# A change to a kernel

A Trainium2 kernel in Tile for eight cores. Each change is traced through the code before it is run; then its result is given, and at the end why.

## The inputs

From the reference program:

~~~python
kernel_name = 'mk_flamingo_gated_d2_seqx_r8_c36bc8'
~~~

The reference program's inputs, by name, type and shape, before any split over the cores:

~~~text
x: bfloat16 [8, 56, 128]
ctx_1024: bfloat16 [8, 1500, 128]
g_xattn: bfloat16 [2]
g_ffn: bfloat16 [2]
L0_xattn_Wq: bfloat16 [128, 128]
L0_xattn_bq: bfloat16 [128]
L0_xattn_Wk: bfloat16 [128, 128]
L0_xattn_bk: bfloat16 [128]
L0_xattn_Wv: bfloat16 [128, 128]
L0_xattn_bv: bfloat16 [128]
L0_xattn_Wo: bfloat16 [128, 128]
L0_xattn_bo: bfloat16 [128]
L0_ffn_Wr: bfloat16 [128, 8]
L0_ffn_W1: bfloat16 [8, 128, 512]
L0_ffn_b1: bfloat16 [8, 512]
L0_ffn_W2: bfloat16 [8, 512, 128]
L0_ffn_b2: bfloat16 [8, 128]
L1_xattn_Wk: bfloat16 [128, 128]
L1_xattn_Wv: bfloat16 [128, 128]
L1_xattn_bv: bfloat16 [128]
L1_xattn_Wq: bfloat16 [128, 128]
L1_xattn_bq: bfloat16 [128]
L1_xattn_Wo: bfloat16 [128, 128]
L1_xattn_bo: bfloat16 [128]
L1_ffn_w1: bfloat16 [512, 128]
L1_ffn_conv_w: bfloat16 [512, 1, 3]
L1_ffn_conv_b: bfloat16 [512]
L1_ffn_w2: bfloat16 [128, 512]
~~~

## The kernel

This version passes the check below. Lines that stand in the diff are not repeated here, as marked.

~~~python
import numpy as np
import ml_dtypes
import concourse.bass as bass
import concourse.tile as tile
from concourse import mybir
F32 = mybir.dt.float32
BF = mybir.dt.bfloat16
F16 = mybir.dt.float16
ALU = mybir.AluOpType
ACT = mybir.ActivationFunctionType
AX = mybir.AxisListType
S = 56
D = 128
H = 16
E = 8
NT = 12
KT = 125
NK = 1500
EPS = 1e-5
MAGIC = 12582912.0
LNEXP = "natural_log_exp_and_others"
def input_shard_spec():
    b = ("core_a", "core_b", "hbm")
    return {"x": (b, None, None), "ctx_1024": (b, None, None)}
def kernel(tc, ins, outs):
    nc = tc.nc
    V, A, G, T = nc.vector, nc.scalar, nc.gpsimd, nc.tensor
    out = outs[0]
    p = np.arange(128)
    cb = np.zeros((128, 128 + 448), np.float32)
    cb[:, 0:128] = np.arange(128)[None, :]
    diag = np.full((128, E, S), 99.0, np.float32)
    for t in range(S):
        diag[t, :, t] = np.arange(E)
    cb[:, 128:] = diag.reshape(128, -1)
    const_b = nc.inline_tensor(cb.astype(ml_dtypes.bfloat16), "const_b")
    with (
        tc.sbuf_pool(name="w", bufs=1) as wp,
# ... lines 39 to 45 stand in the diff
        def st(name, shape, dt=F32):
            return sp.tile(shape, dt, name=name)
        def mps(name, shape, dt=F32):
            return pm.tile(shape, dt, name=name, tag="m")
        sched = tc.manual_schedule()
        sched.__enter__()
        x_sb = W("x_sb", [S, D])
        ctx = W("ctx", [KT, NT, D])
        ctx_d = ins["ctx_1024"][0].rearrange("(p t) d -> p t d", t=NT)
        wq, wk, wv, wo = (W("w" + n, [D, D]) for n in "qkvo")
# ... lines 56 to 118 stand in the diff
            o, n, _ = ro[nm_]
# ... lines 120 to 148 stand in the diff
            A.activation(l[:], src, ACT.Ln, bias=epsc[0:S], scale=scale)
            r = st(name + "_r", [S, 1])
            A.activation(r[:], l[:], ACT.Exp, scale=-0.5)
            return r
        def stats(name, ap):
            b6 = st(name + "_b6", [S, 6])
            V.bn_stats(b6[:], ap)
# ... lines 156 to 214 stand in the diff
            for w in range(2):
                for i in range(4):
                    for j in range(4):
                        lw = (vvX[:, t, :] if w == 0 else onX[:])[:, 136 * i + 32 * j:136 * i + 32 * j + 32]
                        h = 4 * j + i
# ... lines 220 to 255 stand in the diff
        tg = W("tg", [128, 4], F32)
        A.activation(tg[:], tg_ps[:], ACT.Exp, scale=2.0)
# ... lines 258 to 266 stand in the diff
        bc2 = W("bc2", [128, 3])
        V.tensor_copy(bc2[:], bc2_ps[:])
        bvb = W("bvb", [128, 2, S])
        V.tensor_copy(bvb[:], bc2[:, 0:2].unsqueeze(2).to_broadcast([128, 2, S]))
        woX = W("woX", [D, 256])
        V.tensor_copy(woX[:, 0:128], wo[:])
        wst = W("wst", [D, 6], F32)
        V.bn_stats(wst[:], wo[:])
# ... lines 275 to 283 stand in the diff
        xr = W("xr", [S, 2, D], F32)
        V.scalar_tensor_tensor(xr[:, 0, :], c0_ps[:], tg[0:S, 0:1], x_sb[:], ALU.mult, ALU.add)
        xmv = stats("xr", xr[:, 0, :])
        V.tensor_scalar_sub(xr[:, 1, :], xr[:, 0, :], xmv[:, 0:1])
        wrs_ps = mps("wrs_ps", [128, E])
# ... lines 289 to 315 stand in the diff
        V.tensor_scalar(am[:], am_ps[:], 1.0 / 65536.0, 1e-5, ALU.mult, ALU.max)
        ws = W("ws", [128, 2], F32)
        V.reciprocal(ws[:], am[:])
        def ternary(name, src, k):
            a = W(name + "_a", [128, 512])
            b = W(name + "_b", [128, 512])
            V.tensor_scalar(a[:], src, ws[:, k:k + 1], 0.5, ALU.mult, ALU.is_gt)
            V.tensor_scalar(b[:], src, ws[:, k:k + 1], -0.5, ALU.mult, ALU.is_lt)
            t_ = W(name + "_t", [128, 512])
            V.tensor_tensor(t_[:], a[:], b[:], op=ALU.subtract)
            return t_
        t1 = ternary("t1", f1[:].rearrange("p c d -> p (c d)"), 0)
        cwf = W("cwf", [128, 4, 3], F32)
        V.tensor_scalar_mul(cwf[:], cw[:], am[:, 0:1])
        tks = []
        for k in range(3):
            tk = W("tk%d" % k, [128, 4, D])
# ... lines 333 to 572 stand in the diff
        xo = st("xo", [S, D], BF)
        V.scalar_tensor_tensor(xo[:], y2_ps[:], osc[:], x3[:], ALU.mult, ALU.add)
        sched.__exit__(None, None, None)
        every = W("every", [S, 8, D])
        with tc.collective(replica_groups=[list(range(8))], shared_outs=[every[:]], sems=1) as cc:
            (recv,) = cc.sems
            cc.remote_dma_broadcast_einops(every[:], xo[:], remote_sem=recv, repeat="R p f -> S p R f")
            cc.wait_inc(recv, 16, acquire=[every[:]])
        nc.sync.dma_start(out=out.rearrange("b s d -> s b d"), in_=every[:])
~~~

## The check

Each version is built for the chip and then run in the instruction-level simulator with its race detector on. The run must end, and the outputs must be finite and agree with the reference within bounds. A version can fail by a data race, a semaphore race, a deadlock, NaN or inf, wrong values, a read of memory that it has not written, or a refusal by the build. The simulator fills memory that was never written with NaN and refuses most reads of bytes that still belong to an earlier tile. Tile gives a tile its slot at its first write; tiles of one tag take their slots in the order in which the code first writes them, while other ready work may be reordered; a deadlock over slots is found when the kernel is built.

## Change 1, to the kernel above

~~~diff
--- before.py
+++ after.py
@@ -39,7 +39,7 @@
         tc.sbuf_pool(name="s", bufs=1) as sp,
         tc.psum_pool(name="psc", bufs=2) as psc,
         tc.psum_pool(name="pacc", bufs=1) as pacc,
-        tc.psum_pool(name="pm", bufs=2) as pm,
+        tc.psum_pool(name="pm", bufs=3) as pm,
     ):
         def W(name, shape, dt=BF):
             return wp.tile(shape, dt, name=name)
@@ -56,63 +56,42 @@
         cB = W("cB", [128, 576])
         dma = nc.sync.dma_start
         dma(out=x_sb[:], in_=ins["x"][0])
-        dma(out=ctx[:, 0:4, :], in_=ctx_d[:, 0:4, :])
+        dma(out=ctx[:, 0:2, :], in_=ctx_d[:, 0:2, :])
         dma(out=wk[:], in_=ins["L0_xattn_Wk"][:, :])
-        dma(out=ctx[:, 4:8, :], in_=ctx_d[:, 4:8, :])
         dma(out=wq[:], in_=ins["L0_xattn_Wq"][:, :])
-        dma(out=ctx[:, 8:12, :], in_=ctx_d[:, 8:12, :])
+        dma(out=ctx[:, 2:6, :], in_=ctx_d[:, 2:6, :])
         dma(out=wv[:], in_=ins["L0_xattn_Wv"][:, :])
+        dma(out=ctx[:, 6:12, :], in_=ctx_d[:, 6:12, :])
         dma(out=wo[:], in_=ins["L0_xattn_Wo"][:, :])
         wr = W("wr", [D, E])
         dma(out=wr[:], in_=ins["L0_ffn_Wr"][:, :])
         lwk, lwv, lwq, lwo = (W("l" + n, [D, D]) for n in ("wk", "wv", "wq", "wo"))
-        for t_, k_ in ((lwk, "Wk"), (lwq, "Wq"), (lwo, "Wo"), (lwv, "Wv")):
-            dma(out=t_[:], in_=ins["L1_xattn_" + k_][:, :])
-        dma(out=cB[:], in_=const_b[:, :])
         f1 = W("f1", [128, 4, D])
         f2 = W("f2", [D, 512])
         cw = W("cw", [128, 4, 3])
         dma(out=f1[:], in_=ins["L1_ffn_w1"].rearrange("(p c) d -> p c d", c=4))
         dma(out=f2[:], in_=ins["L1_ffn_w2"][:, :])
         dma(out=cw[:], in_=ins["L1_ffn_conv_w"].rearrange("(p c) o k -> p c (o k)", c=4))
-        b1 = W("b1", [128, 512])
-        b2 = W("b2", [128, D])
+        for t_, k_ in ((lwk, "Wk"), (lwq, "Wq"), (lwo, "Wo"), (lwv, "Wv")):
+            dma(out=t_[:], in_=ins["L1_xattn_" + k_][:, :])
+        dma(out=cB[:], in_=const_b[:, :])
         w1 = W("w1", [D, E, 512])
         w2 = W("w2", [128, E, 4, D])
         w1d = ins["L0_ffn_W1"].rearrange("e d f -> d e f")
         w2d = ins["L0_ffn_W2"].rearrange("e (p c) d -> p e c d", c=4)
-        ones_b = W("ones_b", [128, 128])
-        V.memset(ones_b[:], 1.0)
-        epsc = W("epsc", [128, 1], F32)
-        V.memset(epsc[:], EPS)
-        V.memset(b1[:], 0.0)
-        V.memset(b2[:], 0.0)
-        idb_t = W("idb", [128, 128])
-        G.affine_select(out=idb_t[:], in_=ones_b[:], pattern=[[-1, 128]], compare_op=ALU.is_equal,
-                        fill=0.0, base=0, channel_multiplier=1)
-        idb = idb_t[:]
-        rows = W("rows", [1, 6 * 128 + 512 + 4])
+        for i in range(4):
+            dma(out=w1[:, 2 * i:2 * i + 2], in_=w1d[:, 2 * i:2 * i + 2])
+        for i in range(4):
+            dma(out=w2[:, 2 * i:2 * i + 2], in_=w2d[:, 2 * i:2 * i + 2])
+        row_list = [
+            ("bq", "L0_xattn_bq", 128), ("gx", "g_xattn", 2), ("gf", "g_ffn", 2), ("bv", "L0_xattn_bv", 128),
+            ("bo", "L0_xattn_bo", 128), ("bv1", "L1_xattn_bv", 128), ("bq1", "L1_xattn_bq", 128),
+            ("bo1", "L1_xattn_bo", 128), ("cvb", "L1_ffn_conv_b", 512),
+        ]
+        rows = W("rows", [1, sum(n for _, _, n in row_list)])
         ro = {}
         off = 0
-        row_list = []
-        for nm_, key, n in [
-            ("bq", "L0_xattn_bq", 128), ("bk", "L0_xattn_bk", 128),
-            ("gx", "g_xattn", 2), ("gf", "g_ffn", 2), ("bv", "L0_xattn_bv", 128), ("bo", "L0_xattn_bo", 128),
-            ("bv1", "L1_xattn_bv", 128), ("bq1", "L1_xattn_bq", 128), ("bo1", "L1_xattn_bo", 128),
-            ("cvb", "L1_ffn_conv_b", 512),
-        ]:
-            if off + n > 6 * 128 + 516:
-                break
-            row_list.append((nm_, key, off, n))
-            off += n
-        rows = W("rows2", [1, off + 512])
-        off = 0
-        for nm_, key, n in [
-            ("bq", "L0_xattn_bq", 128), ("bk", "L0_xattn_bk", 128),
-            ("gx", "g_xattn", 2), ("gf", "g_ffn", 2), ("bv", "L0_xattn_bv", 128), ("bo", "L0_xattn_bo", 128),
-            ("bv1", "L1_xattn_bv", 128), ("bq1", "L1_xattn_bq", 128), ("bo1", "L1_xattn_bo", 128),
-            ("cvb", "L1_ffn_conv_b", 512),
-        ]:
+        for nm_, key, n in row_list:
             ro[nm_] = (off, n, key)
             off += n
         def row(nm_):
@@ -120,29 +99,64 @@
             return rows[0:1, o:o + n]
         def load_row(nm_, eng=G):
             eng.dma_start(out=row(nm_), in_=ins[ro[nm_][2]][:].unsqueeze(0))
+        ones_b = W("ones_b", [128, 128])
+        V.memset(ones_b[:], 1.0)
+        epsc = W("epsc", [128, 1], F32)
+        V.memset(epsc[:], EPS)
+        ctxT = W("ctxT", [D, 1504])
+        V.memset(ctxT[:, NK:1504], 0.0)
+        kT = W("kT", [D, 1504])
+        V.memset(kT[:, NK:1504], 0.0)
+        vvX = W("vvX", [KT, NT, 576])
+        onX = W("onX", [KT, 576])
+        V.memset(vvX[:, 0:2], 0.0)
+        V.memset(onX[:], 0.0)
+        V.memset(onX[:].rearrange("p (i x) -> p i x", x=144)[:, :, 0:128]
+                 .rearrange("p i (j y) -> p i j y", y=32)[:, :, :, 0:8], 1.0)
+        idb_t = W("idb", [128, 128])
+        G.affine_select(out=idb_t[:], in_=ones_b[:], pattern=[[-1, 128]], compare_op=ALU.is_equal,
+                        fill=0.0, base=0, channel_multiplier=1)
+        idb = idb_t[:]
         load_row("bq")
-        load_row("bk")
         hm0 = W("hm0", [128, H, S])
         G.affine_select(out=hm0[:], in_=ones_b[:, 0:1].unsqueeze(2).to_broadcast([128, H, S]), pattern=[[-8, H], [0, S]],
                         compare_op=ALU.is_ge, fill=0.0, base=0, channel_multiplier=1)
         hmask = W("hmask", [128, H, S])
         G.affine_select(out=hmask[:], in_=hm0[:], pattern=[[8, H], [0, S]],
                         compare_op=ALU.is_ge, fill=0.0, base=7, channel_multiplier=-1)
+        G.memset(vvX[:, 2:6].bitcast(F32), 0.0)
+        G.memset(vvX[:, 6:12].bitcast(F32), 0.0)
         for nm_ in ("gx", "gf", "bv", "bo", "bv1", "bq1", "bo1", "cvb"):
             load_row(nm_)
-        vvX = W("vvX", [KT, NT, 576])
-        G.memset(vvX[:], 0.0)
-        onX = W("onX", [KT, 576])
-        G.memset(onX[:], 0.0)
-        G.memset(onX[:].rearrange("p (i x) -> p i x", x=144)[:, :, 0:128]
-                 .rearrange("p i (j y) -> p i j y", y=32)[:, :, :, 0:8], 1.0)
         idf_t = W("idf", [128, 128], F32)
         G.tensor_copy(idf_t[:], idb)
         idf = idf_t[:]
         ones_f = W("ones_f", [128, 128], F32)
         G.memset(ones_f[:], 1.0)
+        b1 = W("b1", [128, 512])
+        b2 = W("b2", [128, D])
+        G.memset(b1[:], 0.0)
+        G.memset(b2[:], 0.0)
         G.dma_start(out=b1[0:E, :], in_=ins["L0_ffn_b1"][:, :])
         G.dma_start(out=b2[0:E, :], in_=ins["L0_ffn_b2"][:, :])
+        cmat = W("cmat", [128, 128])
+        G.tensor_scalar(cmat[:], idb, -1.0 / D, None, ALU.add)
+        oh = W("oh", [S, 128])
+        G.memset(oh[:], 0.0)
+        ohs = W("ohs", [S, 128])
+        G.memset(ohs[:], 0.0)
+        idh = W("idh", [S, S], F16)
+        G.tensor_copy(idh[:], idb[0:S, 0:S])
+        xqT = W("xqT", [D, 58], BF)
+        G.memset(xqT[:], 0.0)
+        xc3 = W("xc3", [S, 129], F32)
+        G.memset(xc3[:, 128:129], float(1e-5 * np.sqrt(EPS)))
+        am2 = W("am2", [S, 3], F32)
+        G.memset(am2[:, 2:3], 1e-5)
+        m15 = W("m15", [128, 1], F32)
+        G.memset(m15[:], -1536.0)
+        cvb = W("cvb_r", [1, 4, 128])
+        G.tensor_copy(cvb[:], row("cvb").rearrange("o (p c) -> o c p", c=4))
         A.preload_act_table_set(LNEXP)
         def rstd(name, src, scale):
             l = st(name + "_ln", [S, 1])
@@ -156,59 +170,73 @@
             mv = st(name + "_mv", [S, 2])
             V.bn_aggr(mv[:], b6[:])
             return mv
-        ctxT = W("ctxT", [D, 1504])
-        V.memset(ctxT[:, NK:1504], 0.0)
-        kT = W("kT", [D, 1504])
-        V.memset(kT[:, NK:1504], 0.0)
+        CK = [(0, 2), (2, 4), (6, 4), (10, 2)]
+        def ctx_t(c):
+            t0, n = CK[c]
+            cps = mps("ctxT_ps", [128, 4, 128], BF)
+            for j in range(n):
+                T.transpose(cps[:, j, 0:KT], ctx[:, t0 + j, :], idb[0:KT, 0:KT])
+            return cps
+        def ctx_ev(c, cps, cp):
+            t0, n = CK[c]
+            cp(ctxT[:, KT * t0:KT * (t0 + n)].rearrange("p (j k) -> p j k", j=n), cps[:, 0:n, 0:KT])
+        def k_proj(c):
+            t0, n = CK[c]
+            kps = mps("k_ps", [128, 500])
+            T.matmul(kps[:, 0:KT * n], wk[:], ctxT[:, KT * t0:KT * (t0 + n)], start=True, stop=True)
+            return kps
+        def k_ev(c, kps, cp):
+            t0, n = CK[c]
+            cp(kT[:, KT * t0:KT * (t0 + n)], kps[:, 0:KT * n])
+        def v_proj(c):
+            t0, n = CK[c]
+            vps = mps("v_ps", [128, 4, 128])
+            for j in range(n):
+                t = t0 + j
+                T.matmul(vps[:, j, :], ctxT[:, KT * t:KT * t + 128], wv[:], start=True, stop=True)
+            for j in range(n):
+                dst = (vvX[:, t0 + j, :].rearrange("p (i x) -> p i x", x=144)[:, :, 0:128]
+                       .rearrange("p i (j y) -> p i j y", y=32)[:, :, :, 0:8])
+                V.tensor_copy(dst, vps[0:KT, j, :].rearrange("p (j i y) -> p i j y", j=4, i=4))
         mv = stats("l1", x_sb[:])
         r0 = rstd("l1", mv[:, 1:2], 1.0)
-        bcol_ps = mps("bcol_ps", [128, 2])
-        T.matmul(bcol_ps[:, 0:1], row("bq"), ones_b[0:1, 0:1], start=True, stop=True)
-        T.matmul(bcol_ps[:, 1:2], row("bk"), ones_b[0:1, 0:1], start=True, stop=True)
-        def ctx_t(c):
-            cps = mps("ctxT_ps", [128, 4, 128], BF)
-            for j in range(4):
-                T.transpose(cps[:, j, 0:KT], ctx[:, 4 * c + j, :], idb[0:KT, 0:KT])
-            return cps
-        def k_proj(c):
-            kps = mps("k_ps", [128, 500])
-            T.matmul(kps[:], wk[:], ctxT[:, 500 * c:500 * c + 500], start=True, stop=True)
-            return kps
-        def ctxT_dst(c):
-            return ctxT[:, 500 * c:500 * c + 500].rearrange("p (j k) -> p j k", j=4)
         cps = ctx_t(0)
-        V.tensor_copy(ctxT_dst(0), cps[:, :, 0:KT])
-        bcol = W("bcol", [128, 2], F32)
-        V.tensor_copy(bcol[:], bcol_ps[:])
+        ctx_ev(0, cps, V.tensor_copy)
         xh = st("xh", [S, D], BF)
         V.tensor_scalar(xh[:], x_sb[:], mv[:, 0:1], r0[:], ALU.subtract, ALU.mult)
+        kps = k_proj(0)
+        k_ev(0, kps, A.copy)
         xhT_ps = mps("xhT_ps", [128, S], BF)
         T.transpose(xhT_ps[:], xh[:], idb[0:S, 0:S])
         xhT = st("xhT", [D, S], BF)
         V.tensor_copy(xhT[:], xhT_ps[:])
-        kps = k_proj(0)
-        A.activation(kT[:, 0:500], kps[:], ACT.Identity, bias=bcol[:, 1:2])
         qT_ps = mps("qT_ps", [128, S])
-        T.matmul(qT_ps[:], wq[:], xhT[:], start=True, stop=True)
+        T.matmul(qT_ps[:], row("bq"), ones_b[0:1, 0:S], start=True, stop=False)
+        T.matmul(qT_ps[:], wq[:], xhT[:], start=False, stop=True)
         qT = st("qT", [D, S], BF)
-        V.tensor_scalar(qT[:], qT_ps[:], bcol[:, 0:1], float(1.0 / np.sqrt(8.0)), ALU.add, ALU.mult)
+        V.tensor_copy(qT[:], qT_ps[:])
         qblk = st("qblk", [D, H, S], BF)
         for hh in range(2):
             V.tensor_tensor(qblk[:, 8 * hh:8 * hh + 8, :], qT[:].unsqueeze(1).to_broadcast([D, 8, S]),
                             hmask[:, 8 * hh:8 * hh + 8, :], op=ALU.mult)
         cps = ctx_t(1)
-        A.copy(ctxT_dst(1), cps[:, :, 0:KT])
+        ctx_ev(1, cps, A.copy)
         sc_t = {}
         pT_t = {}
         acc = pacc.tile([128, 2, S], F32, name="acc", tag="acc")
+        SC0 = float(1.0 / np.sqrt(8.0))
         def scores(t):
             sc = psc.tile([128, 2, 512], F32, name="sc", tag="sc")
             for hh in range(2):
                 T.matmul(sc[:, hh, 0:448], kT[:, KT * t:KT * t + 128], qblk[:, 8 * hh:8 * hh + 8, :], start=True, stop=True)
             sc_t[t] = sc
-        def expo(t):
-            pT = wp.tile([KT, H * S], BF, name="pT", tag="pT", bufs=4)
-            A.activation(pT[:].rearrange("p (a b) -> p a b", a=2), sc_t[t][0:KT, :, 0:448], ACT.Exp)
+        def expo(t, split=False):
+            pT = wp.tile([KT, H * S], BF, name="pT", tag="pT", bufs=5)
+            if split:
+                for hh in range(2):
+                    A.activation(pT[:, 448 * hh:448 * hh + 448], sc_t[t][0:KT, hh, 0:448], ACT.Exp, scale=SC0)
+            else:
+                A.activation(pT[:].rearrange("p (a b) -> p a b", a=2), sc_t[t][0:KT, :, 0:448], ACT.Exp, scale=SC0)
             pT_t[t] = pT
         def pv(t):
             pT = pT_t[t]
@@ -220,36 +248,38 @@
                         T.matmul(acc[32 * j:32 * j + 32, w, :], lw, pT[:, S * h:S * h + S],
                                  start=(t == 0 and w == 0 and i == 0), stop=(t == NT - 1 and i == 3),
                                  tile_position=(0, 32 * j), skip_group_check=True)
-        def v_proj(c):
-            vps = mps("v_ps", [128, 4, 128])
-            for j in range(4):
-                t = 4 * c + j
-                T.matmul(vps[:, j, :], ctxT[:, KT * t:KT * t + 128], wv[:], start=True, stop=True)
-            for j in range(4):
-                dst = (vvX[:, 4 * c + j, :].rearrange("p (i x) -> p i x", x=144)[:, :, 0:128]
-                       .rearrange("p i (j y) -> p i j y", y=32)[:, :, :, 0:8])
-                V.tensor_copy(dst, vps[0:KT, j, :].rearrange("p (j i y) -> p i j y", j=4, i=4))
         scores(0)
-        expo(0)
+        expo(0, split=True)
+        kps = k_proj(1)
+        k_ev(1, kps, V.tensor_copy)
         scores(1)
         expo(1)
-        kps = k_proj(1)
-        V.tensor_scalar_add(kT[:, 500:1000], kps[:], bcol[:, 1:2])
         v_proj(0)
-        scores(2)
-        pv(0)
         cps = ctx_t(2)
-        V.tensor_copy(ctxT_dst(2), cps[:, :, 0:KT])
-        expo(2)
-        scores(3)
+        ctx_ev(2, cps, V.tensor_copy)
+        def pair(n):
+            if n < 5:
+                scores(2 * n + 2)
+                scores(2 * n + 3)
+            pv(2 * n)
+            pv(2 * n + 1)
+            if n < 5:
+                expo(2 * n + 2)
+                expo(2 * n + 3)
+        pair(0)
         kps = k_proj(2)
-        V.tensor_scalar_add(kT[:, 1000:1500], kps[:], bcol[:, 1:2])
-        pv(1)
+        k_ev(2, kps, V.tensor_copy)
         v_proj(1)
-        expo(3)
-        scores(4)
-        pv(2)
+        cps = ctx_t(3)
+        ctx_ev(3, cps, V.tensor_copy)
+        pair(1)
+        kps = k_proj(3)
+        k_ev(3, kps, V.tensor_copy)
         v_proj(2)
+        asum = W("asum", [128, 2], F32)
+        V.tensor_reduce(asum[:, 0:1], f1[:].rearrange("p c d -> p (c d)"), AX.X, ALU.add, apply_absolute_value=True)
+        pair(2)
+        v_proj(3)
         tg_ps = mps("tg_ps", [128, 4])
         o = ro["gx"][0]
         T.matmul(tg_ps[:], ones_b[0:1, :], rows[0:1, o:o + 4], start=True, stop=True)
@@ -258,9 +288,6 @@
         V.tensor_scalar_add(tg[:], tg[:], 1.0)
         V.reciprocal(tg[:], tg[:])
         V.tensor_scalar(tg[:], tg[:], -2.0, 1.0, ALU.mult, ALU.add)
-        expo(4)
-        scores(5)
-        pv(3)
         bc2_ps = mps("bc2_ps", [128, 3])
         for i, n_ in enumerate(("bv", "bv1", "bq1")):
             T.matmul(bc2_ps[:, i:i + 1], row(n_), ones_b[0:1, 0:1], start=True, stop=True)
@@ -275,9 +302,7 @@
         wst2 = W("wst2", [D, 2], F32)
         V.bn_aggr(wst2[:], wst[:])
         V.tensor_scalar_sub(woX[:, 128:256], wo[:], wst2[:, 0:1])
-        expo(5)
-        scores(6)
-        pv(4)
+        pair(3)
         c0_ps = mps("c0_ps", [S, 128])
         T.matmul(c0_ps[:], bvb[:, 0, :], wo[:], start=True, stop=False)
         T.matmul(c0_ps[:], ones_b[0:1, 0:S], row("bo"), start=False, stop=True)
@@ -289,27 +314,12 @@
         T.matmul(wrs_ps[:], ones_b[:], wr[:], start=True, stop=True)
         wrc = W("wrc", [D, E], F32)
         V.scalar_tensor_tensor(wrc[:], wrs_ps[:], -1.0 / D, wr[:], ALU.mult, ALU.add)
-        expo(6)
-        scores(7)
-        pv(5)
+        V.tensor_reduce(asum[:, 1:2], f2[:], AX.X, ALU.add, apply_absolute_value=True)
+        pair(4)
         xrT_ps = mps("xrT_ps", [128, S])
         T.transpose(xrT_ps[:], xr[:, 0, :], idf[0:S, 0:S])
         xrT = W("xrT", [D, S], F32)
         V.tensor_copy(xrT[:], xrT_ps[:])
-        M_ps = mps("M_ps", [128, 128])
-        T.matmul(M_ps[:], lwq[:], lwk[:], start=True, stop=True)
-        Mb = W("Mb", [D, D])
-        V.tensor_copy(Mb[:], M_ps[:])
-        asum = W("asum", [128, 2], F32)
-        V.tensor_reduce(asum[:, 0:1], f1[:].rearrange("p c d -> p (c d)"), AX.X, ALU.add, apply_absolute_value=True)
-        V.tensor_reduce(asum[:, 1:2], f2[:], AX.X, ALU.add, apply_absolute_value=True)
-        expo(7)
-        scores(8)
-        pv(6)
-        Ms_ps = mps("Ms_ps", [128, 128])
-        T.matmul(Ms_ps[:], ones_b[:], Mb[:], start=True, stop=True)
-        Mc = W("Mc", [D, D])
-        V.scalar_tensor_tensor(Mc[:], Ms_ps[:], -1.0 / D, Mb[:], ALU.mult, ALU.add)
         am_ps = mps("am_ps", [128, 2])
         T.matmul(am_ps[:], ones_f[:], asum[:], start=True, stop=True)
         am = W("am", [128, 2], F32)
@@ -333,240 +343,240 @@
             G.tensor_tensor(tk[:], t1[:].rearrange("p (c d) -> p c d", c=4),
                             cwf[:, :, k:k + 1].to_broadcast([128, 4, D]), op=ALU.mult)
             tks.append(tk)
-        t2 = ternary("t2", f2[:], 1)
-        expo(8)
-        scores(9)
-        pv(7)
+        fsc = W("fsc", [128, 1], F32)
+        V.tensor_scalar_mul(fsc[:], am[:, 1:2], tg[:, 3:4])
         bqk_ps = mps("bqk_ps", [128, 1])
         T.matmul(bqk_ps[:], lwk[:], bc2[:, 2:3], start=True, stop=True)
-        bqk = W("bqk", [D, 1], F32)
-        V.tensor_copy(bqk[:], bqk_ps[:])
+        bqk = W("bqk", [D, S])
+        V.tensor_copy(bqk[:], bqk_ps[:].to_broadcast([D, S]))
+        pair(5)
+        rec = st("rec", [128, S])
+        V.reciprocal(rec[:], acc[:, 1, :])
+        nm = st("nm", [128, S], BF)
+        V.tensor_tensor(nm[:], acc[:, 0, :], rec[:], op=ALU.mult)
+        M_ps = mps("M_ps", [128, 128])
+        T.matmul(M_ps[:], lwq[:], lwk[:], start=True, stop=True)
+        Mb = W("Mb", [D, D])
+        A.copy(Mb[:], M_ps[:])
         woT_ps = mps("woT_ps", [128, 128], BF)
         T.transpose(woT_ps[:], lwo[:], idb)
         lwoT = W("lwoT", [D, D])
-        V.tensor_copy(lwoT[:], woT_ps[:])
-        expo(9)
-        scores(10)
-        pv(8)
+        A.copy(lwoT[:], woT_ps[:])
+        x1_ps = mps("x1_ps", [S, 128])
+        T.matmul(x1_ps[:], nm[:], woX[:, 128:256], start=True, stop=True)
+        x1T_ps = mps("x1T_ps", [128, S])
+        T.matmul(x1T_ps[:], woX[:, 0:128], nm[:], start=True, stop=True)
+        xc1 = st("xc1", [S, D], BF)
+        V.scalar_tensor_tensor(xc1[:], x1_ps[:], tg[0:S, 0:1], xr[:, 1, :], ALU.mult, ALU.add)
+        x1T = st("x1T", [D, S])
+        V.scalar_tensor_tensor(x1T[:], x1T_ps[:], tg[:, 0:1], xrT[:], ALU.mult, ALU.add)
+        Mc_ps = mps("Mc_ps", [128, 128])
+        T.matmul(Mc_ps[:], cmat[:], Mb[:], start=True, stop=True)
+        Mc = W("Mc", [D, D])
+        A.copy(Mc[:], Mc_ps[:])
+        rl_ps = pacc.tile([S, E], F32, name="rl_ps", tag="acc")
+        T.matmul(rl_ps[:], x1T[:], wrc[:], start=True, stop=True)
+        sq = st("sq", [S, D])
+        ss1 = st("ss1", [S, 1])
+        A.activation(sq[:], xc1[:], ACT.Square, accum_out=ss1[:])
+        r1 = rstd("l2", ss1[:], 1.0 / D)
+        m8 = st("m8", [S, 8])
+        V.max(m8[:], rl_ps[:])
+        ix = st("ix", [S, 8], mybir.dt.uint32)
+        V.max_index(ix[:], m8[:], rl_ps[:])
+        z0 = st("z0", [S, E])
+        V.tensor_scalar_sub(z0[:], rl_ps[:], m8[:, 0:1])
+        ixf = st("ixf", [S, 1])
+        V.tensor_copy(ixf[:], ix[:, 0:1])
+        ex = st("ex", [S, E])
+        esum = st("esum", [S, 1])
+        A.activation(ex[:], z0[:], ACT.Exp, scale=r1[:], accum_out=esum[:])
+        A.preload_act_table(ACT.Gelu)
+        G.tensor_scalar(oh[:, 0:E], cB[0:S, 0:E], ixf[:], None, ALU.is_equal)
+        B1 = st("B1", [S, E, S], BF)
+        xm_ps = mps("xm_ps", [128, E, S])
+        xm = st("xm", [D, E, S], BF)
+        for g in range(2):
+            V.tensor_scalar(B1[:, 4 * g:4 * g + 4].rearrange("p e t -> p (e t)"), cB[0:S, 128 + 224 * g:352 + 224 * g],
+                            ixf[:], r1[:], ALU.is_equal, ALU.mult)
+            T.matmul(xm_ps[:, 4 * g:4 * g + 4], xc1[:], B1[:, 4 * g:4 * g + 4], start=True, stop=True)
+        sr = st("sr", [S, 1])
+        V.reciprocal(sr[:], esum[:])
+        V.tensor_copy(xm[:, 0:4], xm_ps[:, 0:4])
+        V.tensor_copy(xm[:, 4:8], xm_ps[:, 4:8])
+        V.tensor_scalar_mul(sr[:], sr[:], tg[0:S, 2:3])
+        G.tensor_scalar(ohs[:, 0:E], oh[:, 0:E], sr[:], None, ALU.mult)
+        B2 = st("B2", [S, E, S], BF)
+        V.tensor_scalar(B2[:].rearrange("p e t -> p (e t)"), cB[0:S, 128:576], ixf[:], sr[:], ALU.is_equal, ALU.mult)
+        h_ps = psc.tile([128, 2, 512], F32, name="h_ps", tag="sc")
+        w1v = w1[:].rearrange("d e (p c) -> d e c p", c=4)
+        b1v = b1[:].rearrange("e (p c) -> e c p", c=4)
+        oT_ps = pacc.tile([128, 2, S], F32, name="oT_ps", tag="acc")
+        oT = st("oT", [128, 2, S], BF)
+        mk = st("mk", [128, E, S], BF)
+        hg = st("hg", [128, 4, S], BF)
+        def h_ap(c):
+            return h_ps[:, c % 2, 64 * (c // 2):64 * (c // 2) + S]
+        def w1_mm(c):
+            for e in range(E):
+                T.matmul(h_ap(c), w1v[:, e, c, :], xm[:, e, :], start=(e == 0), stop=False, skip_group_check=True)
+        def b1_mm(c):
+            T.matmul(h_ap(c), b1v[:, c, :], oT[:, 0, :], start=False, stop=True, skip_group_check=True)
+        T.matmul(oT_ps[:, 0, :], oh[:], idb[0:S, 0:S], start=True, stop=True, skip_group_check=True)
+        V.tensor_copy(oT[:, 0, :], oT_ps[:, 0, :])
+        w1_mm(0)
+        b1_mm(0)
+        A.activation(hg[:, 0, :], h_ap(0), ACT.Gelu)
+        mk_ps = mps("mk_ps", [128, E, S])
+        T.matmul(mk_ps[:], ones_b[0:S, :], B2[:], start=True, stop=True)
+        T.matmul(oT_ps[:, 1, :], ohs[:], idb[0:S, 0:S], start=True, stop=True, skip_group_check=True)
+        A.copy(mk[:, 4:8], mk_ps[:, 4:8])
+        V.tensor_copy(mk[:, 0:4], mk_ps[:, 0:4])
+        V.tensor_copy(oT[:, 1, :], oT_ps[:, 1, :])
+        x2T_ps = mps("x2T_ps", [128, S])
+        T.matmul(x2T_ps[:], idf, x1T[:], start=True, stop=False)
+        hm = st("hm", [128, 4, E, S], BF)
+        def w2_mm(c):
+            for e in range(E):
+                T.matmul(x2T_ps[:], w2[:, e, c, :], hm[:, c, e, :], start=False, stop=(c == 3 and e == E - 1))
+        for c in range(4):
+            if c < 3:
+                w1_mm(c + 1)
+                b1_mm(c + 1)
+                A.activation(hg[:, c + 1, :], h_ap(c + 1), ACT.Gelu)
+            if c == 2:
+                T.matmul(x2T_ps[:], b2[:], oT[:, 1, :], start=False, stop=False)
+            V.tensor_tensor(hm[:, c], hg[:, c, :].unsqueeze(1).to_broadcast([128, E, S]), mk[:], op=ALU.mult)
+            w2_mm(c)
+        A.preload_act_table_set(LNEXP)
+        s1 = psc.tile([128, 2, 512], F32, name="s1", tag="sc")
+        def s1_ap(t):
+            return s1[:, t // 8, S * (t % 8):S * (t % 8) + S]
+        x2Tb = st("x2Tb", [D, S], BF)
+        V.tensor_copy(x2Tb[:], x2T_ps[:])
+        x2T = st("x2T", [D, S])
+        V.tensor_copy(x2T[:], x2T_ps[:])
+        xcT_ps = mps("xcT_ps", [128, S])
+        T.matmul(xcT_ps[:], cmat[:], x2Tb[:], start=True, stop=True)
+        q1_ps = mps("q1_ps", [128, S])
+        T.matmul(q1_ps[:], Mc[:], x2Tb[:], start=True, stop=True)
+        sqT = st("sqT", [D, S], BF)
+        A.activation(sqT[:], xcT_ps[:], ACT.Square)
+        ss2_ps = mps("ss2_ps", [128, S])
+        T.matmul(ss2_ps[:], ones_b[:], sqT[:], start=True, stop=True)
+        lnT = st("lnT", [D, S])
+        A.activation(lnT[:], ss2_ps[:], ACT.Ln, bias=epsc[:], scale=1.0 / D)
+        r2b = st("r2b", [D, S])
+        A.activation(r2b[:], lnT[:], ACT.Exp, scale=-0.5)
+        qT1 = st("qT1", [D, S], BF)
+        V.tensor_tensor(qT1[:], q1_ps[:], r2b[:], op=ALU.mult)
+        for t in range(NT):
+            T.matmul(s1_ap(t), ctxT[:, KT * t:KT * t + 128], bqk[:], start=(t % 8 == 0), stop=False, skip_group_check=True)
+        x2_ps = mps("x2_ps", [S, 128])
+        T.transpose(x2_ps[:], x2T[:], idf)
         N_ps = mps("N_ps", [128, 128])
         T.matmul(N_ps[:], lwv[:], lwoT[:], start=True, stop=True)
-        Nb = W("Nb", [D, 256])
-        V.tensor_copy(Nb[:, 0:128], N_ps[:])
-        nst = W("nst", [D, 6], F32)
-        V.bn_stats(nst[:], N_ps[:])
-        nst2 = W("nst2", [D, 2], F32)
-        V.bn_aggr(nst2[:], nst[:])
-        V.tensor_scalar_sub(Nb[:, 128:256], N_ps[:], nst2[:, 0:1])
         c1_ps = mps("c1_ps", [S, 128])
         T.matmul(c1_ps[:], bvb[:, 1, :], lwoT[:], start=True, stop=False)
         T.matmul(c1_ps[:], ones_b[0:1, 0:S], row("bo1"), start=False, stop=True)
+        p1 = st("p1", [KT, NT, S], BF)
+        for t in range(NT):
+            T.matmul(s1_ap(t), ctxT[:, KT * t:KT * t + 128], qT1[:], start=False, stop=True, skip_group_check=True)
+            if t % 4 == 3:
+                g = t // 4
+                o = S * 4 * (g % 2)
+                A.activation(p1[:, 4 * g:4 * g + 4, :].rearrange("p t s -> p (t s)"), s1[0:KT, g // 2, o:o + 224],
+                             ACT.Exp, scale=float(1.0 / np.sqrt(128.0)))
         c1 = W("c1", [S, D], F32)
         V.tensor_scalar_mul(c1[:], c1_ps[:], tg[0:S, 1:2])
-        expo(10)
-        scores(11)
-        pv(9)
+        Nb = W("Nb", [D, 256])
+        V.tensor_scalar_mul(Nb[:, 0:128], N_ps[:], tg[:, 1:2])
+        nst = W("nst", [D, 6], F32)
+        V.bn_stats(nst[:], Nb[:, 0:128])
+        nst2 = W("nst2", [D, 2], F32)
+        V.bn_aggr(nst2[:], nst[:])
+        V.tensor_scalar_sub(Nb[:, 128:256], Nb[:, 0:128], nst2[:, 0:1])
+        x2r = st("x2r", [S, 2, D])
+        V.tensor_tensor(x2r[:, 0, :], x2_ps[:], c1[:], op=ALU.add)
+        mv2b = stats("x2r", x2r[:, 0, :])
+        V.tensor_scalar_sub(x2r[:, 1, :], x2r[:, 0, :], mv2b[:, 0:1])
         w1k = W("w1k", [D, 3, 4, 128])
         def w1k_build(k):
             wps = mps("w1k_ps", [128, 4, 128], BF)
             for c in range(4):
                 T.transpose(wps[:, c, :], tks[k][:, c, :], idb)
             V.tensor_copy(w1k[:, k], wps[:])
-        w1k_build(0)
-        expo(11)
-        pv(10)
-        w2T = W("w2T", [128, 4, D])
-        w2ps = mps("w2T_ps", [128, 4, 128], BF)
-        for c in range(4):
-            T.transpose(w2ps[:, c, :], t2[:].rearrange("p (a c) -> p a c", c=4)[:, :, c], idb)
-        V.tensor_copy(w2T[:], w2ps[:])
-        fsc = W("fsc", [128, 1], F32)
-        V.tensor_scalar_mul(fsc[:], am[:, 1:2], tg[:, 3:4])
-        cvb = W("cvb_r", [1, 4, 128])
-        G.tensor_copy(cvb[:], row("cvb").rearrange("o (p c) -> o c p", c=4))
-        xqT = st("xqT", [D, 58], BF)
-        G.memset(xqT[:], 0.0)
-        for i in range(4):
-            dma(out=w1[:, 2 * i:2 * i + 2], in_=w1d[:, 2 * i:2 * i + 2])
-        for i in range(4):
-            dma(out=w2[:, 2 * i:2 * i + 2], in_=w2d[:, 2 * i:2 * i + 2])
-        pv(11)
-        rec = st("rec", [128, S])
-        V.reciprocal(rec[:], acc[:, 1, :])
-        nm = st("nm", [128, S], BF)
-        V.tensor_tensor(nm[:], acc[:, 0, :], rec[:], op=ALU.mult)
-        x1T_ps = mps("x1T_ps", [128, S])
-        T.matmul(x1T_ps[:], woX[:, 0:128], nm[:], start=True, stop=True)
-        x1_ps = mps("x1_ps", [S, 128])
-        T.matmul(x1_ps[:], nm[:], woX[:, 128:256], start=True, stop=True)
-        x1T = st("x1T", [D, S])
-        V.scalar_tensor_tensor(x1T[:], x1T_ps[:], tg[:, 0:1], xrT[:], ALU.mult, ALU.add)
-        xc1 = st("xc1", [S, D], BF)
-        V.scalar_tensor_tensor(xc1[:], x1_ps[:], tg[0:S, 0:1], xr[:, 1, :], ALU.mult, ALU.add)
-        rl_ps = mps("rl_ps", [S, E])
-        T.matmul(rl_ps[:], x1T[:], wrc[:], start=True, stop=True)
-        sq = st("sq", [S, D])
-        ss1 = st("ss1", [S, 1])
-        A.activation(sq[:], xc1[:], ACT.Square, accum_out=ss1[:])
-        r1 = rstd("l2", ss1[:], 1.0 / D)
-        rl = st("rl", [S, E])
-        V.tensor_copy(rl[:], rl_ps[:])
-        m8 = st("m8", [S, 8])
-        V.max(m8[:], rl[:])
-        ix = st("ix", [S, 8], mybir.dt.uint32)
-        V.max_index(ix[:], m8[:], rl[:])
-        ixf = st("ixf", [S, 1])
-        V.tensor_copy(ixf[:], ix[:, 0:1])
-        nb = st("nb", [S, 1])
-        V.tensor_scalar(nb[:], m8[:, 0:1], r1[:], -1.0, ALU.mult, ALU.mult)
-        B1 = st("B1", [S, E, S], BF)
-        V.tensor_scalar(B1[:].rearrange("p e t -> p (e t)"), cB[0:S, 128:576], ixf[:], r1[:], ALU.is_equal, ALU.mult)
-        xm_ps = mps("xm_ps", [128, E, S])
-        T.matmul(xm_ps[:], xc1[:], B1[:], start=True, stop=True)
-        ex = st("ex", [S, E])
-        esum = st("esum", [S, 1])
-        A.activation(ex[:], rl[:], ACT.Exp, bias=nb[:], scale=r1[:], accum_out=esum[:])
-        xm = st("xm", [D, E, S], BF)
-        V.tensor_copy(xm[:, 0:4], xm_ps[:, 0:4])
-        A.copy(xm[:, 4:8], xm_ps[:, 4:8])
-        A.preload_act_table(ACT.Gelu)
-        sr = st("sr", [S, 1])
-        V.reciprocal(sr[:], esum[:])
-        V.tensor_scalar_mul(sr[:], sr[:], tg[0:S, 2:3])
-        B2 = st("B2", [S, E, S], BF)
-        V.tensor_scalar(B2[:].rearrange("p e t -> p (e t)"), cB[0:S, 128:576], ixf[:], sr[:], ALU.is_equal, ALU.mult)
-        oh = st("oh", [S, 128], BF)
-        V.tensor_scalar(oh[:], cB[0:S, 0:128], ixf[:], None, ALU.is_equal)
-        IS = st("IS", [S, 2, S], BF)
-        V.tensor_copy(IS[:, 0, :], idb[0:S, 0:S])
-        V.tensor_scalar_mul(IS[:, 1, :], idb[0:S, 0:S], sr[:])
-        h_ps = [psc.tile([128, 2, 512], F32, name="h_ps%d" % g, tag="sc") for g in range(2)]
-        w1v = w1[:].rearrange("d e (p c) -> d e c p", c=4)
-        b1v = b1[:].rearrange("e (p c) -> e c p", c=4)
-        mk_ps = mps("mk_ps", [128, E, S])
-        oT_ps = pacc.tile([128, 2, S], F32, name="oT_ps", tag="acc")
-        oT = st("oT", [128, 2, S], BF)
-        mk = st("mk", [128, E, S], BF)
-        def w1_mm(g, e):
-            for cc in range(2):
-                T.matmul(h_ps[g][:, cc, 0:S], w1v[:, e, 2 * g + cc, :], xm[:, e, :], start=(e == 0), stop=False)
-        def b1_mm(g):
-            for cc in range(2):
-                T.matmul(h_ps[g][:, cc, 0:S], b1v[:, 2 * g + cc, :], oT[:, 0, :], start=False, stop=True)
-        for e in range(E):
-            w1_mm(0, e)
-        T.matmul(mk_ps[:], ones_b[0:S, :], B2[:], start=True, stop=True)
-        T.matmul(oT_ps[:], oh[:], IS[:], start=True, stop=True)
-        V.tensor_copy(oT[:], oT_ps[:])
-        V.tensor_copy(mk[:], mk_ps[:])
-        for e in range(4):
-            w1_mm(1, e)
-        b1_mm(0)
-        hg = st("hg", [128, 4, S], BF)
-        A.activation(hg[:, 0:2, :], h_ps[0][:, :, 0:S], ACT.Gelu)
-        for e in range(4, E):
-            w1_mm(1, e)
-        b1_mm(1)
-        A.activation(hg[:, 2:4, :], h_ps[1][:, :, 0:S], ACT.Gelu)
-        A.preload_act_table_set(LNEXP)
-        hm = st("hm", [128, 4, E, S], BF)
-        x2T_ps = mps("x2T_ps", [128, S])
-        T.matmul(x2T_ps[:], b2[:], oT[:, 1, :], start=True, stop=False)
-        for c in range(4):
-            V.tensor_tensor(hm[:, c], hg[:, c, :].unsqueeze(1).to_broadcast([128, E, S]), mk[:], op=ALU.mult)
-            for e in range(E):
-                T.matmul(x2T_ps[:], w2[:, e, c, :], hm[:, c, e, :], start=False, stop=(c == 3 and e == E - 1))
-        x2T = st("x2T", [D, S])
-        V.tensor_tensor(x2T[:], x2T_ps[:], x1T[:], op=ALU.add)
-        x2Tb = st("x2Tb", [D, S], BF)
-        V.tensor_tensor(x2Tb[:], x2T_ps[:], x1T[:], op=ALU.add)
-        x2_ps = mps("x2_ps", [S, 128])
-        T.transpose(x2_ps[:], x2T[:], idf)
-        qr_ps = pacc.tile([S, 128], F32, name="qr_ps", tag="acc")
-        T.matmul(qr_ps[:], x2Tb[:], Mc[:], start=True, stop=True)
-        mv2 = stats("l3", x2_ps[:])
-        qr = st("qr", [S, D], BF)
-        A.copy(qr[:], qr_ps[:])
-        r2 = rstd("l3", mv2[:, 1:2], 1.0)
-        x2r = st("x2r", [S, 2, D])
-        V.tensor_tensor(x2r[:, 0, :], x2_ps[:], c1[:], op=ALU.add)
-        Dr = st("Dr", [S, S], BF)
-        V.tensor_scalar_mul(Dr[:], idb[0:S, 0:S], r2[:])
-        qT1_ps = mps("qT1_ps", [128, S])
-        T.matmul(qT1_ps[:], qr[:], Dr[:], start=True, stop=True)
-        qT1 = st("qT1", [D, S], BF)
-        V.tensor_scalar_add(qT1[:], qT1_ps[:], bqk[:])
-        for k in (1, 2):
+        for k in range(3):
             w1k_build(k)
-        mv2b = stats("x2r", x2r[:, 0, :])
-        V.tensor_scalar_sub(x2r[:, 1, :], x2r[:, 0, :], mv2b[:, 0:1])
-        s1 = psc.tile([128, 2, 512], F32, name="s1", tag="sc")
-        p1 = st("p1", [KT, NT, S], BF)
         u_ps = pacc.tile([128, S], F32, name="u_ps", tag="acc")
         d_ps = mps("d_ps", [S, 1])
-        for hh in range(2):
-            for j in range(6):
-                t = 6 * hh + j
-                T.matmul(s1[:, hh, 56 * j:56 * j + 56], ctxT[:, KT * t:KT * t + 128], qT1[:], start=True, stop=True)
-            A.activation(p1[:, 6 * hh:6 * hh + 6, :].rearrange("p t s -> p (t s)"), s1[0:KT, hh, 0:336], ACT.Exp,
-                         scale=float(1.0 / np.sqrt(128.0)))
-        for hh in range(2):
-            for t in range(6 * hh, 6 * hh + 6):
+        for g in range(3):
+            for t in range(4 * g, 4 * g + 4):
                 T.matmul(u_ps[:], ctx[:, t, :], p1[:, t, :], start=(t == 0), stop=(t == NT - 1))
-        for t in range(NT):
-            T.matmul(d_ps[:], p1[:, t, :], ones_b[0:KT, 0:1], start=(t == 0), stop=(t == NT - 1))
+            for t in range(4 * g, 4 * g + 4):
+                T.matmul(d_ps[:], p1[:, t, :], ones_b[0:KT, 0:1], start=(t == 0), stop=(t == NT - 1))
         ub = st("ub", [D, S], BF)
         V.tensor_copy(ub[:], u_ps[:])
         y_ps = mps("y_ps", [S, 256])
         T.matmul(y_ps[:], ub[:], Nb[:], start=True, stop=True)
         rd = st("rd", [S, 1])
         V.reciprocal(rd[:], d_ps[:])
-        V.tensor_scalar_mul(rd[:], rd[:], tg[0:S, 1:2])
-        f_ps = psc.tile([S, 512], F32, name="f_ps", tag="sc")
-        T.matmul(f_ps[:], ones_b[0:1, 0:S], cvb[:].rearrange("o c p -> o (c p)"), start=True, stop=False)
-        xc3 = st("xc3", [S, D])
-        V.scalar_tensor_tensor(xc3[:], y_ps[:, 128:256], rd[:], x2r[:, 1, :], ALU.mult, ALU.add)
+        f_ps = psc.tile([S, 2, 512], F32, name="f_ps", tag="sc")
+        for hh in range(2):
+            T.matmul(f_ps[:, hh, 0:256], ones_b[0:1, 0:S], cvb[:, 2 * hh:2 * hh + 2].rearrange("o c p -> o (c p)"),
+                     start=True, stop=False)
+        V.scalar_tensor_tensor(xc3[:, 0:128], y_ps[:, 128:256], rd[:], x2r[:, 1, :], ALU.mult, ALU.add)
         amx = st("amx", [S, 1])
         V.tensor_reduce(amx[:], xc3[:], AX.X, ALU.max, apply_absolute_value=True)
         ss3 = st("ss3", [S, 1])
-        A.activation(sq[:], xc3[:], ACT.Square, accum_out=ss3[:])
+        A.activation(sq[:], xc3[:, 0:128], ACT.Square, accum_out=ss3[:])
         r3 = rstd("l4", ss3[:], 1.0 / D)
         A.preload_act_table(ACT.Silu)
+        ic3 = st("ic3", [S, 1])
+        V.reciprocal(ic3[:], amx[:])
+        q0 = st("q0", [S, D])
+        V.tensor_scalar(q0[:], xc3[:, 0:128], ic3[:], 127.0, ALU.mult, ALU.mult)
+        q1b = st("q1b", [S, D], BF)
+        V.tensor_scalar(q1b[:], q0[:], MAGIC, -MAGIC, ALU.add, ALU.add)
         cc3 = st("cc3", [S, 1])
-        V.tensor_scalar(cc3[:], amx[:], 1.0 / 127.0, float(1e-5 * np.sqrt(EPS) / 127.0), ALU.mult, ALU.max)
-        ic3 = st("ic3", [S, 1])
-        V.reciprocal(ic3[:], cc3[:])
-        q1 = st("q1", [S, D])
-        V.tensor_scalar(q1[:], xc3[:], ic3[:], MAGIC, ALU.mult, ALU.add)
-        q1b = st("q1b", [S, D], BF)
-        V.tensor_scalar(q1b[:], q1[:], -MAGIC, 127.0, ALU.add, ALU.min)
+        V.tensor_scalar(cc3[:], amx[:], 1.0 / 127.0, r3[:], ALU.mult, ALU.mult)
         Dq = st("Dq", [S, S], BF)
-        V.tensor_scalar(Dq[:], idb[0:S, 0:S], cc3[:], r3[:], ALU.mult, ALU.mult)
+        V.tensor_scalar_mul(Dq[:], idb[0:S, 0:S], cc3[:])
+        w2T = W("w2T", [128, 4, D])
         xq_ps = mps("xq_ps", [128, S])
         T.matmul(xq_ps[:], q1b[:], Dq[:], start=True, stop=True)
         V.tensor_copy(xqT[:, 1:57], xq_ps[:])
-        for k in range(3):
-            T.matmul(f_ps[:], xqT[:, k:k + S], w1k[:, k].rearrange("d c p -> d (c p)"), start=False, stop=(k == 2))
+        sl = st("sl", [S, 512])
+        for hh in range(2):
+            for k in range(3):
+                T.matmul(f_ps[:, hh, 0:256], xqT[:, k:k + S], w1k[:, k, 2 * hh:2 * hh + 2].rearrange("d c p -> d (c p)"),
+                         start=False, stop=(k == 2))
+            A.activation(sl[:, 256 * hh:256 * hh + 256], f_ps[:, hh, 0:256], ACT.Silu)
+        t2 = ternary("t2", f2[:], 1)
+        w2ps = mps("w2T_ps", [128, 4, 128], BF)
+        for c in range(4):
+            T.transpose(w2ps[:, c, :], t2[:].rearrange("p (a c) -> p a c", c=4)[:, :, c], idb)
         x3 = st("x3", [S, D])
         V.scalar_tensor_tensor(x3[:], y_ps[:, 0:128], rd[:], x2r[:, 0, :], ALU.mult, ALU.add)
-        sl = st("sl", [S, 512])
-        A.activation(sl[:], f_ps[:], ACT.Silu)
-        am2 = st("am2", [S, 1])
-        V.tensor_reduce(am2[:], sl[:], AX.X, ALU.max, apply_absolute_value=True)
+        for hh in range(2):
+            V.tensor_reduce(am2[:, hh:hh + 1], sl[:, 256 * hh:256 * hh + 256], AX.X, ALU.max, apply_absolute_value=True)
+        A.copy(w2T[:], w2ps[:])
         cc4 = st("cc4", [S, 1])
-        V.tensor_scalar(cc4[:], am2[:], 1.0 / 127.0, 1e-5 / 127.0, ALU.mult, ALU.max)
+        am2j = st("am2j", [S, 3])
+        V.tensor_scalar(am2j[:], am2[:], 1.0 / 127.0, None, ALU.mult, ALU.max, accum_out=cc4[:])
         ic4 = st("ic4", [S, 1])
         V.reciprocal(ic4[:], cc4[:])
         q2 = st("q2", [S, 4, 128], F16)
-        V.tensor_scalar(q2[:].rearrange("s c p -> s (c p)"), sl[:], ic4[:], 1536.0, ALU.mult, ALU.add)
+        q2T = st("q2T", [128, 4, S], BF)
+        for hh in range(2):
+            V.tensor_scalar(q2[:, 2 * hh:2 * hh + 2].rearrange("s c p -> s (c p)"), sl[:, 256 * hh:256 * hh + 256],
+                            ic4[:], 1536.0, ALU.mult, ALU.add)
+            q2T_ps = mps("q2T_ps", [128, 2, S], F16)
+            for c in range(2):
+                T.transpose(q2T_ps[:, c, :], q2[:, 2 * hh + c, :], idh[:])
+            A.activation(q2T[:, 2 * hh:2 * hh + 2], q2T_ps[:], ACT.Identity, bias=m15[:])
         osc = st("osc", [S, 1])
         V.tensor_scalar_mul(osc[:], cc4[:], fsc[0:S])
-        q2T_ps = mps("q2T_ps", [128, 4, S], F16)
-        idh = W("idh", [S, S], F16)
-        G.tensor_copy(idh[:], idb[0:S, 0:S])
-        for c in range(4):
-            T.transpose(q2T_ps[:, c, :], q2[:, c, :], idh[:])
-        q2T = st("q2T", [128, 4, S], BF)
-        V.tensor_scalar(q2T[:], q2T_ps[:], -1536.0, 127.0, ALU.add, ALU.min)
         y2_ps = mps("y2_ps", [S, 128])
         for c in range(4):
             T.matmul(y2_ps[:], q2T[:, c, :], w2T[:, c, :], start=(c == 0), stop=(c == 3))
~~~

### Trace

1. Hunks in order.
 - Pools: `pm` goes from 2 to 3 slots.
 - Loads: context chunks become 2/4/6 tiles, `w1`, `w2`, `f1`, `f2`, `cw` load earlier, and `rows` is rebuilt without `bk`.
 - Constants: new `cmat`, `oh`, `ohs`, `idh`, `xc3`, `am2`, `m15`; memsets move between V and G.
 - Projections: chunks `CK` of 2, 4, 4, 2 tiles; key bias dropped; `bq` joins the PSUM group; the 1/sqrt(8) moves into the exponent.
 - Attention: `pair(n)`, `pT` with 5 slots.
 - Routing: `rl_ps` in `acc`, halved `B1`, `h_ps` as one two-bank tile, residual folded into `x2T_ps`.
 - Layer 1: normalisation on transposed data, `bqk` accumulated in `s1`, gate moved into `Nb`.
 - FFN 1: `f_ps` split over two banks, `am2` with an accumulator, `q2T` on ScalarE.

2. PSUM space. An `sc` tile is [128,2,512] fp32, 4 KiB, two banks; two slots take 4 banks. `acc` takes 1 and `pm` takes 3. The sum is 8, and the Trainium skill gives 8 banks of 2 KiB per partition. `f_ps` [S,2,512] is again two banks. The fit is exact.

3. Row offsets. `bq` sits at 0, `gx` at 128, `gf` at 130, `bv` at 132. `rows[0:1, o:o + 4]` with o=128 takes gx and gf, both loaded before use. `ro[nm_] = (off, n, key)` matches `o, n, _ = ro[nm_]`. No printed line asks for `row("bk")` any more. A key bias adds a per-query constant over all keys, which softmax removes.

4. Do the 128-wide windows read unwritten columns of `kT`? `k_ev(0)` writes 0:250.
 - `scores(0)` reads 0:128.
 - `scores(1)` reads 125:253, and `k_ev(1)`, writing 250:750, stands before it.
 - `pair(0)` reads 250:378 and 375:503.
 - `pair(1)`: `scores(5)` reads 625:753; `k_ev(2)` has written 750:1250 by then.
 - `pair(3)`: `scores(9)` reads 1125:1253; `k_ev(3)` precedes `pair(2)`.
 - `scores(11)` reads 1375:1503, where `V.memset(kT[:, NK:1504], 0.0)` supplies the tail.

5. The same question for `ctxT` in `v_proj`. `v_proj(0)` at t=1 reads 125:253 after `ctx_ev(1, cps, A.copy)`. `v_proj(1)` at t=5 reads 625:753 after `ctx_ev(2)`. `v_proj(2)` at t=9 reads to 1253 after `ctx_ev(3)`. `v_proj(3)` reaches 1503, inside the memset. `pair(1)` uses tiles 2 and 3 from `v_proj(1)`; `pair(5)` uses 10 and 11 from `v_proj(3)`. `vvX` is zeroed over 0:2, 2:6 and 6:12, all twelve tiles.

6. Slots in `pair`. `scores(2)` needs the slot of `sc` 0, whose reader `expo(0)` is already emitted; `scores(3)` likewise needs `expo(1)`. In `pair(4)`, `scores(10)` and `scores(11)` follow `expo(8)` and `expo(9)` of `pair(3)`. At most four `pT` tiles are live against `bufs=5`. No cycle arises.

7. Tag `m` around its crowded places. `M_ps`, `woT_ps`, `x1_ps` fill three; `x1T_ps` needs `M_ps`, freed by the earlier `A.copy(Mb[:], M_ps[:])`. `mk_ps` and `x2T_ps` coexist, and the expert loop opens no further `m` tile. `x2T_ps` is read out before `xcT_ps`; then `xcT_ps`, `q1_ps`, `ss2_ps` are three. `x2_ps` needs `xcT_ps`, which `sqT` has read; `x2_ps`, `N_ps` and `c1_ps` are then released before `w1k_build`. At the end `d_ps`, `y_ps`, `xq_ps` are three; `w2ps` needs `d_ps`, read by `V.reciprocal(rd[:], d_ps[:])`. Every release stands earlier in the code.

8. Tag `acc` has one slot: `acc`, `rl_ps`, `oT_ps`, `u_ps`. `nm` is the last reader of `acc` and precedes `rl_ps`; `z0` ends `rl_ps`; both `oT` copies precede `u_ps`. This is serial.

9. Written-bits in `h_ps`. `h_ap(0)` and `h_ap(2)` share bank 0 at columns 0 and 64; 1 and 3 share bank 1. Does the start of chunk 2 spoil chunk 0? `b1_mm(0)` closed chunk 0 before `w1_mm(1)`, and per the Trainium skill a starting matmul clears bits over the bank, not data. The Gelu read of the bank is ordered with that write by Tile's bank tracking.

10. `s1`. For t=0 and t=8 `start=(t % 8 == 0)` clears each bank. For t=1..7 the bits are clear in fresh columns, so the `bqk` matmul overwrites. All twelve come before the `qT1` pass, which then adds. The last column is 56*7+56=448 of 512. `q1_ps` is Mc.T @ x2Tb, equal to the transpose of the old `qr`; `r2b` is the same reciprocal root, broadcast by `ones_b`.

11. Residual: `T.matmul(x2T_ps[:], idf, x1T[:], start=True, stop=False)` puts x1T in as fp32; the bf16 products add, and `b2` joins at c=2, before the stop at c=3, e=7. `oh` has zeros beyond column E from its memset, as do the spare rows of `b1` and `b2`.

12. Quantisation. `xc3` column 128 holds the floor, so `amx` includes it; 127*x/amx, then +MAGIC and -MAGIC round in an fp32 ALU. The dropped clamp matters only above 127.5, which the ratio cannot reach. `cc3` equals amx/127 times r3, as before. `am2` column 2 holds 1e-5; columns 0 and 1 are written per half.

13. `V.tensor_scalar(am2j[:], am2[:], 1.0 / 127.0, None, ALU.mult, ALU.max, accum_out=cc4[:])`. Is the accumulator folded by the second op? The Trainium skill mentions such an accumulator output but not which op folds. Read as a max over three scaled columns, it gives max(am2)/127, positive whether or not a zero seed enters. This remains the least certain operand form.

14. Legality. G's compute touches only SBUF, among it `cB`, `oh`, `idb`, `row("cvb")`. V reads of `rl_ps` take one PSUM tensor, with `m8` in SBUF. `q2T_ps` rows are 56 fp16 elements, even in length and 4-byte aligned. `A.activation(..., ACT.Identity, bias=m15[:])` follows Silu; the Trainium skill puts cheap functions in every set. `mk_ps` is read by A and V in one bank; Tile serialises that pair.

15. Weighing. No printed access lacks a writer, no slot wait points forward, and the algebra agrees. The riskiest new read is `scores(1)` past column 250, closed by `k_ev(1, kps, V.tensor_copy)` standing before it. Remaining doubt lies with the accumulator form of step 13 and the full eight banks. The forecast is a pass.

Verdict before the run: it passes the check (chance of passing: 82 in 100).

### Result

The version passed the check.

## Why change 1 passed

A near version deadlocked:

~~~text
concourse.bass_interp.DeadlockException: Deadlock detected!
Tile xm_ps_860 (needed by I-863, InstMatmult from kernel.py::405) is waiting for a slot of tag 'm' of pool 'pm' (bufs=3); all of that tag's slots are held by Mc_ps_830, N_ps_834, c1_ps_836.
If the tiles on a line above must be live at the same time, raise bufs= for their tag or give some of them another tag.
Core 0, ins I-865, InstMatmult from kernel.py::405 deadlocked waiting for instruction I-863, InstMatmult from kernel.py::405 to start in instruction I-865
Core 0, ins I-868, InstTensorCopy from kernel.py::408 deadlocked waiting for instruction I-863, InstMatmult from kernel.py::405 to complete in instruction I-868
[cut]
~~~

From that version to this one:

~~~diff
--- before.py
+++ after.py
@@ -373,11 +373,8 @@
         Mc_ps = mps("Mc_ps", [128, 128])
         T.matmul(Mc_ps[:], cmat[:], Mb[:], start=True, stop=True)
+        Mc = W("Mc", [D, D])
+        A.copy(Mc[:], Mc_ps[:])
         rl_ps = pacc.tile([S, E], F32, name="rl_ps", tag="acc")
         T.matmul(rl_ps[:], x1T[:], wrc[:], start=True, stop=True)
-        N_ps = mps("N_ps", [128, 128])
-        T.matmul(N_ps[:], lwv[:], lwoT[:], start=True, stop=True)
-        c1_ps = mps("c1_ps", [S, 128])
-        T.matmul(c1_ps[:], bvb[:, 1, :], lwoT[:], start=True, stop=False)
-        T.matmul(c1_ps[:], ones_b[0:1, 0:S], row("bo1"), start=False, stop=True)
         sq = st("sq", [S, D])
         ss1 = st("ss1", [S, 1])
@@ -452,6 +449,4 @@
             V.tensor_tensor(hm[:, c], hg[:, c, :].unsqueeze(1).to_broadcast([128, E, S]), mk[:], op=ALU.mult)
             w2_mm(c)
-        Mc = W("Mc", [D, D])
-        A.copy(Mc[:], Mc_ps[:])
         A.preload_act_table_set(LNEXP)
         s1 = psc.tile([128, 2, 512], F32, name="s1", tag="sc")
@@ -477,7 +472,12 @@
         V.tensor_tensor(qT1[:], q1_ps[:], r2b[:], op=ALU.mult)
         for t in range(NT):
-            T.matmul(s1_ap(t), ctxT[:, KT * t:KT * t + 128], bqk[:], start=True, stop=False, skip_group_check=True)
+            T.matmul(s1_ap(t), ctxT[:, KT * t:KT * t + 128], bqk[:], start=(t % 8 == 0), stop=False, skip_group_check=True)
         x2_ps = mps("x2_ps", [S, 128])
         T.transpose(x2_ps[:], x2T[:], idf)
+        N_ps = mps("N_ps", [128, 128])
+        T.matmul(N_ps[:], lwv[:], lwoT[:], start=True, stop=True)
+        c1_ps = mps("c1_ps", [S, 128])
+        T.matmul(c1_ps[:], bvb[:, 1, :], lwoT[:], start=True, stop=False)
+        T.matmul(c1_ps[:], ones_b[0:1, 0:S], row("bo1"), start=False, stop=True)
         p1 = st("p1", [KT, NT, S], BF)
         for t in range(NT):
~~~

The place most easily broken is tag `m` of `pm`, three slots, just before `xm_ps`. A tile holds its slot until its last reader. In the passing version `A.copy(Mc[:], Mc_ps[:])` directly follows the `Mc_ps` matmul, and `N_ps` and `c1_ps` are first written only after `x2_ps`.

The near version wrote `Mc_ps`, `N_ps` and `c1_ps` in a row. It read `Mc_ps` only after the expert loop, and `N_ps` and `c1_ps` only after the score exponents. `xm_ps` was a fourth tile, and all three late readers stand behind the work that it feeds. The message says exactly this: `xm_ps_860`, needed by I-863, waits while `Mc_ps_830`, `N_ps_834` and `c1_ps_836` hold all slots; I-868 then waits for I-863. The rule comes from the message together with the order of the code.

The last hunk also changes `start=True` to `start=(t % 8 == 0)`. By the PSUM skill page each start clears the written-bits of its whole bank, so the later `qT1` pass would overwrite the `bqk` term in every column block but the last started in each bank. That would be wrong values; not run, because the deadlock came first.

On a chip. No chip run of this version is shown, and a pass in the simulator leaves that open.

The trace in hindsight. The forecast was right. Step 7 decided it: it walked the `m` slots in code order, and its releases hold on recount. It never named the `Mc_ps` copy before `xm_ps`, which the near version shows to be the tight point; step 15 ranked the `kT` window as riskiest instead.

Step 1 is false in "new `cmat`, `oh`, `ohs`, `idh`, `xc3`, `am2`, `m15`": `oh`, `idh`, `xc3` and `am2` stood in the earlier version, so three are new. Step 10 is right that only t=0 and t=8 start a bank.

Step 12 is loose in "`cc3` equals amx/127 times r3, as before": the earlier `cc3` carried no `r3`, which was multiplied in at `Dq`, so only the product is as before.

Step 13 guessed which operation the accumulator folds by; the result shows only that this form keeps the outputs within bounds in the simulator.

To carry over. When matmuls are hoisted ahead of their evacuating copies in a hand-ordered kernel, list the tiles of the tag whose last reader is still to come at each new first write and compare their number with `bufs`. Where several products share a bank and are later accumulated onto, check which one carries `start`.
